# A change to a kernel

A Trainium2 kernel in Tile for eight cores. Each change is traced through the code before it is run; then its result is given, and at the end why.

## The inputs

From the reference program:

~~~python
kernel_name = 'mk_xattn_ffn_d2_seqx_r4_dc2b4e'
~~~

The reference program's inputs, by name, type and shape, before any split over the cores:

~~~text
x: bfloat16 [8, 256, 256]
ctx_1024: bfloat16 [8, 256, 256]
L0_xattn_Wq: bfloat16 [256, 256]
L0_xattn_bq: bfloat16 [256]
L0_xattn_Wk: bfloat16 [256, 256]
L0_xattn_bk: bfloat16 [256]
L0_xattn_Wv: bfloat16 [256, 256]
L0_xattn_bv: bfloat16 [256]
L0_xattn_Wo: bfloat16 [256, 256]
L0_xattn_bo: bfloat16 [256]
L0_ffn_router_weight: bfloat16 [8, 256]
L0_ffn_w1: bfloat16 [8, 512, 256]
L0_ffn_w2: bfloat16 [8, 256, 256]
L1_xattn_Wq: bfloat16 [256, 256]
L1_xattn_bq: bfloat16 [256]
L1_xattn_Wk: bfloat16 [256, 256]
L1_xattn_bk: bfloat16 [256]
L1_xattn_Wv: bfloat16 [256, 256]
L1_xattn_bv: bfloat16 [256]
L1_ffn_router_w: bfloat16 [8, 256]
L1_ffn_actor_w1: bfloat16 [50, 256]
L1_ffn_actor_b1: bfloat16 [50]
L1_ffn_actor_w2: bfloat16 [6, 50]
L1_ffn_actor_b2: bfloat16 [6]
L1_ffn_gate_w: bfloat16 [8, 672, 256]
L1_ffn_up_w: bfloat16 [8, 672, 256]
L1_ffn_down_w: bfloat16 [8, 256, 672]
~~~

## The kernel

This version passes the check below.

~~~python
import concourse.bass as bass
from concourse import mybir
from concourse.masks import make_identity
BF = mybir.dt.bfloat16
H16 = mybir.dt.float16
F = mybir.dt.float32
A = mybir.ActivationFunctionType
AX = mybir.AxisListType
OP = mybir.AluOpType
EPS = 1e-5
RG = [list(range(8))]
def input_shard_spec():
    b = ("core_a", "core_b", "hbm")
    return {"x": (b, None, None), "ctx_1024": (b, None, None)}
def kernel(tc, ins, outs):
    nc = tc.nc
    from contextlib import ExitStack
    with ExitStack() as es:
        cst = es.enter_context(tc.sbuf_pool(name="cst", bufs=1))
        class Stream:
            pass
        S = []
        for t in range(2):
            st = Stream()
            st.t = t
            st.wk = es.enter_context(tc.sbuf_pool(name=f"wk{t}", bufs=1))
            st.wk4 = es.enter_context(tc.sbuf_pool(name=f"wq{t}", bufs=4))
            st.wk8 = es.enter_context(tc.sbuf_pool(name=f"wr{t}", bufs=7))
            st.lg = es.enter_context(tc.psum_pool(name=f"plg{t}", bufs=1))
            S.append(st)
        U = [es.enter_context(tc.psum_pool(name=f"pun{i}", bufs=1)) for i in range(4)]
        tr = es.enter_context(tc.psum_pool(name="ptr", bufs=1))
        pfl = es.enter_context(tc.psum_pool(name="pfl", bufs=1))
        es.enter_context(tc.manual_schedule())
        busy = [None, None]
        used = [0, 0, 0, 0, 0]
        def bank(pool, name, dt=F, own2=False):
            if isinstance(pool, int):
                own = [0, 1] if pool == 0 else [2, 3]
                if busy[1 - pool] is None and not own2:
                    own = [0, 1, 2, 3]
                i = min(own, key=lambda j: used[j])
                used[4] += 1
                used[i] = used[4]
                pool = U[i]
            return pool.tile([128, 512 if dt == F else 1024], dt, tag="b", name=name)
        def full(name):
            ap = ins[name]
            return ap[tuple(slice(None) for _ in ap.shape)]
        def fl2(ap):
            return ap.rearrange("p a b -> p (a b)")
        W = {}
        P0, P1 = "L0_xattn_", "L1_xattn_"
        def mkw(key, eng):
            W[key] = cst.tile([128, 3, 256], BF, name=key)
            eng.memset(W[key][:, 2, :], 0.0)
        def loadw(key, bias, eng, eng2):
            t = W[key]
            eng.dma_start(out=t[:, 0:2, :], in_=full(key).rearrange("(k p) n -> p k n", p=128))
            eng2.dma_start(out=t[0:1, 2, :], in_=full(bias).unsqueeze(0))
        ident1 = cst.tile([128, 1], H16, name="ident1")
        nc.gpsimd.memset(ident1[:], 1.0)
        zer = cst.tile([128, 128], H16, name="zer")
        nc.vector.memset(zer[:], 1.0)
        flb = [None]
        def fill(n, cols=128):
            if flb[0] == "off":
                return
            if flb[0] is None:
                flb[0] = bank(pfl, "flb")
            for _ in range(n):
                nc.tensor.matmul(flb[0][:, 0:cols], zer[:], zer[:, 0:cols], start=True, stop=True, skip_group_check=True)
        ident = cst.tile([128, 128], H16, name="ident")
        make_identity(nc, ident[:])
        xb = cst.tile([128, 2, 256], BF, name="xb")
        ctxT = cst.tile([128, 2, 256], BF, name="ctxT")
        nc.sync.dma_start_transpose(out=ctxT[:], in_=full("ctx_1024").rearrange("o s h -> (o s) h"))
        nc.scalar.dma_start(out=xb[:], in_=full("x").rearrange("o (t p) h -> p (o t) h", p=128))
        VA = {}
        for l in range(2):
            S[l].qb = cst.tile([128, 4, 4, 128], H16, name=f"qb{l}")
            nc.vector.memset(S[l].qb[:].rearrange("p a b c -> p (a b c)"), 0.0)
            VA[l] = cst.tile([128, 2, 16, 17], H16, name=f"VA{l}")
            nc.gpsimd.memset(VA[l][:, :, :, 16:17], 1.0)
        for k in ("Wk", "Wq", "Wv", "Wo"):
            mkw(P0 + k, nc.gpsimd)
        loadw(P0 + "Wk", P0 + "bk", nc.scalar, nc.gpsimd)
        loadw(P0 + "Wq", P0 + "bq", nc.scalar, nc.gpsimd)
        loadw(P0 + "Wv", P0 + "bv", nc.sync, nc.gpsimd)
        loadw(P0 + "Wo", P0 + "bo", nc.sync, nc.gpsimd)
        ones = cst.tile([128, 256], BF, name="ones")
        mhalf = cst.tile([128, 1], F, name="mhalf")
        nc.vector.memset(mhalf[:], -0.5)
        QW, KW, KT = {}, {}, {}
        for l in range(2):
            KW[l] = cst.tile([128, 3, 16, 32], BF, name=f"WkP{l}")
            QW[l] = cst.tile([128, 3, 16, 32], BF, name=f"WqP{l}")
        nc.vector.memset(KW[0][:], 0.0)
        nc.vector.memset(QW[0][:], 0.0)
        nc.vector.memset(ones[:], 1.0)
        w1T, w2T, gT, uT, dT = [], [], [], [], []
        w1f = full("L0_ffn_w1").rearrange("e i h -> (e i) h")
        w2f = full("L0_ffn_w2").rearrange("e h i -> (e h) i")
        gf = full("L1_ffn_gate_w").rearrange("e i h -> (e i) h")
        uf = full("L1_ffn_up_w").rearrange("e i h -> (e i) h")
        df = full("L1_ffn_down_w").rearrange("e h i -> (e h) i")
        def ldT(lst, name, shape, src):
            t = cst.tile(shape, BF, name=f"{name}{len(lst)}")
            nc.sync.dma_start_transpose(out=t[:], in_=src)
            lst.append(t)
        for c in range(4):
            ldT(w1T, "w1T", [128, 2, 1024], w1f[c * 1024:(c + 1) * 1024, :])
            if c % 2 == 0:
                ldT(w2T, "w2T", [128, 2, 1024], w2f[c * 512:c * 512 + 1024, :])
        for c in range(4):
            ldT(gT, "gT", [128, 2, 1344], gf[c * 1344:(c + 1) * 1344, :])
            ldT(uT, "uT", [128, 2, 1344], uf[c * 1344:(c + 1) * 1344, :])
            ldT(dT, "dT", [128, 5, 512], df[c * 512:(c + 1) * 512, 0:640])
        def prep_pads(l, eng, nm):
            dst = (KW if nm == "k" else QW)[l]
            eng.tensor_copy(dst[:, :, :, 0:16], W[f"L{l}_xattn_W{nm}"][:].rearrange("p k (h d) -> p k h d", d=16))
            eng.memset(dst[0:1, 2, :, 16:17], 4.0 if nm == "k" else (-3.0, -4.0)[l])
        def kv_k(l, pool, gp, dve=False):
            if gp == 0:
                KT[l] = cst.tile([128, 4, 256], H16, name=f"KT{l}")
            pt = bank(pool, "kps")
            for gi in range(2):
                g = gp * 2 + gi
                for k in range(3):
                    nc.tensor.matmul(pt[:, gi * 256:(gi + 1) * 256], fl2(KW[l][:, k, 4 * g:4 * g + 4, :]), ctxT[:, k, :] if k < 2 else ones[:], start=(k == 0), stop=(k == 2))
                    if gi * 3 + k < 5:
                        yield
            o = fl2(KT[l][:, 2 * gp:2 * gp + 2, :])
            if dve:
                nc.vector.tensor_scalar(out=o, in0=pt[:], scalar1=0.25, scalar2=None, op0=OP.mult)
            else:
                nc.scalar.activation(o, pt[:], A.Copy, scale=0.25)
            yield
        def kv_v(l, pool):
            va = VA[l]
            pt = bank(pool, "vps")
            for kb in range(2):
                for k in range(3):
                    nc.tensor.matmul(pt[:, kb * 256:(kb + 1) * 256], ctxT[:, k, kb * 128:(kb + 1) * 128] if k < 2 else ones[:, 0:128], W[f"L{l}_xattn_Wv"][:, k, :], start=(k == 0), stop=(k == 2))
                    if kb * 3 + k < 5:
                        yield
            nc.vector.tensor_copy(va[:, :, :, 0:16], pt[:].rearrange("p (k h d) -> p k h d", k=2, d=16))
            yield
        def kv1():
            flb[0] = "off"
            yield from kv_k(1, pfl, 0, True)
            yield from kv_k(1, pfl, 1, True)
            yield from kv_v(1, pfl)
            flb[0] = None
            yield
            prep_router()
            yield
            while True:
                fill(2)
                yield
        tab = ["exp"]
        tiny = cst.tile([128, 1], F, name="tiny")
        def table(name):
            if tab[0] != name:
                nc.scalar.activation(tiny[:], mhalf[:], A.Exp if name == "exp" else A.Silu)
                tab[0] = name
        def evac(o, i, dve):
            if dve:
                nc.vector.tensor_copy(o, i)
            else:
                nc.scalar.activation(o, i, A.Copy)
        rcs = cst.tile([128, 2, 2, 16], F, name="rcs")
        flag = cst.tile([1, 1], mybir.dt.int32, name="flag")
        def safe():
            ok = cst.tile([128, 2, 2, 16], F, name="ok")
            okl = cst.tile([128, 2, 2, 16], F, name="okl")
            for l, lo, hi in ((0, 0.005, 6e4), (1, 0.005, 6e4)):
                nc.vector.tensor_scalar(out=okl[:, l], in0=rcs[:, l], scalar1=1 / hi, scalar2=None, op0=OP.is_gt)
                nc.vector.scalar_tensor_tensor(out=ok[:, l], in0=rcs[:, l], scalar=1 / lo, in1=okl[:, l], op0=OP.is_lt, op1=OP.mult)
            yield
            om = cst.tile([128, 1], F, name="om")
            nc.vector.tensor_reduce(out=om[:], in_=ok[:].rearrange("p a b c -> p (a b c)"), axis=AX.X, op=OP.min)
            omh = cst.tile([128, 1], H16, name="omh")
            nc.vector.tensor_copy(omh[:], om[:])
            yield
            flb[0] = "off"
            fp = bank(pfl, "flagps")
            nc.tensor.matmul(fp[0:1, 0:1], omh[:], ident1[:], start=True, stop=True)
            yield
            nc.vector.tensor_scalar(out=flag[:], in0=fp[0:1, 0:1], scalar1=-1.0, scalar2=128.0, op0=OP.mult, op1=OP.add)
            yield
        def g_max(l, s):
            nm = s.wk.tile([128, 16, 32], H16, name="nm")
            nc.vector.memset(nm[:], 0.0)
            q1 = s.wk.tile([128, 512], F, name="q1")
            nc.vector.tensor_copy(q1[:], s.qps[:])
            for h in range(16):
                sb = bank(s.t, "smax")
                nc.tensor.matmul(sb[:, 0:256], s.qb[:, h // 4, h % 4, :], KT[l][:, h // 4, :], start=True, stop=True)
                nc.vector.tensor_reduce(out=nm[:, h, 16:17], in_=sb[:, 0:256], axis=AX.X, op=OP.max, negate=True)
                yield 0.6
            pt = bank(tr, "nmT", H16)
            for g in range(4):
                nc.tensor.transpose(pt[:, g * 128:(g + 1) * 128], fl2(nm[:, 4 * g:4 * g + 4, :]), ident[:])
            nc.vector.tensor_tensor(out=q1[:], in0=q1[:], in1=pt[:, 0:512], op=OP.add)
            spread(s, q1, True)
            yield 0.6
        def g_ln(s, src, tag, dve=False, tb=None):
            wk = s.wk
            st = wk.tile([128, 6], F, name="st")
            mv = wk.tile([128, 2], F, name="mv")
            nc.vector.bn_stats(st[:], src)
            yield 0.45
            nc.vector.bn_aggr(mv[:], st[:])
            rstd = wk.tile([128, 1], F, name="rstd")
            nc.vector.tensor_scalar(out=mv[:, 1:2], in0=mv[:, 1:2], scalar1=EPS, scalar2=None, op0=OP.add)
            nc.gpsimd.tensor_tensor(out=rstd[:], in0=mv[:, 1:2], in1=mhalf[:], op=OP.pow)
            yield 0.95
            xn = wk.tile([128, 256], H16, name="xn")
            nc.vector.tensor_scalar(out=xn[:], in0=src, scalar1=mv[:, 0:1], scalar2=rstd[:], op0=OP.subtract, op1=OP.mult)
            yield 0.4
            pt = bank(tb or tr, "xTps", H16)
            for k in range(2):
                nc.tensor.transpose(pt[:, k * 128:(k + 1) * 128], xn[:, k * 128:(k + 1) * 128], ident[:])
            s.hT = wk.tile([128, 2, 128], H16, name="hT" + tag)
            evac(fl2(s.hT[:]), pt[:, 0:256], dve)
            yield 0.7
        def spread(s, ps, dve):
            for j in range(4):
                r = slice(32 * j, 32 * j + 32)
                evac(s.qb[r, :, j, :], ps[r, 0:512].rearrange("p (g t) -> p g t", t=128), j % 2 == 0 if dve is None else dve)
        def g_q(l, s, dve=None):
            qps = bank(tr, "qps")
            for g in range(4):
                for k in range(3):
                    nc.tensor.matmul(qps[:, g * 128:(g + 1) * 128], fl2(QW[l][:, k, 4 * g:4 * g + 4, :]), s.hT[:, k, :] if k < 2 else ones[:, 0:128], start=(k == 0), stop=(k == 2))
            s.qps = qps
            spread(s, qps, dve)
            yield 1.4
        def g_attn(l, s, ahead, side=None, npc=3):
            ops = s.ops = bank(s.lg, "ops")
            sbs = {}
            def scores(b):
                g, kb = b // 2, b % 2
                sb = sbs[b] = bank(s.t, "st", own2=(l == 1))
                nc.tensor.matmul(sb[:], KT[l][:, g, kb * 128:(kb + 1) * 128], s.qb[:, g, :, :].rearrange("p j t -> p (j t)"), start=True, stop=True)
            for b in range(ahead):
                scores(b)
            yield 0.4
            for b in range(8):
                g, kb = b // 2, b % 2
                E = s.wk4.tile([128, 4, 128], H16, name="E")
                nc.scalar.activation(fl2(E[:]), sbs[b][:], A.Exp)
                if b + ahead < 8:
                    scores(b + ahead)
                elif busy[1 - s.t] is None:
                    fill(4)
                if side is not None:
                    for _ in range(npc):
                        next(side, None)
                elif busy[1 - s.t] is None:
                    fill(2)
                for j in range(4):
                    h = 4 * g + j
                    nc.tensor.matmul(ops[:, h * 17:h * 17 + 17], E[:, j, :], VA[l][:, kb, h, :], start=(b == 0 and j == 0), stop=(kb == 1), skip_group_check=True)
                yield 0.5
        def g_norm(l, s, src, dve=False):
            wk = s.wk
            ov = s.ops[:, 0:272].rearrange("p (h d) -> p h d", d=17)
            rc = rcs[:, l, s.t, :]
            nc.vector.reciprocal(rc, ov[:, :, 16])
            yield 0.3
            rcb = rc.unsqueeze(2).to_broadcast([128, 16, 16])
            xo = wk.tile([128, 256], F, name=f"xo{l}")
            cx = wk.tile([128, 256], H16 if l == 0 else F, name=f"cx{l}")
            nc.vector.tensor_tensor(out=cx[:].rearrange("p (h d) -> p h d", d=16), in0=ov[:, :, 0:16], in1=rcb, op=OP.mult)
            if l == 0:
                yield 0.5
                pt = bank(tr, "cTps", H16)
                for k in range(2):
                    nc.tensor.transpose(pt[:, k * 128:(k + 1) * 128], cx[:, k * 128:(k + 1) * 128], ident[:])
                cT = wk.tile([128, 2, 128], H16, name="cT")
                evac(fl2(cT[:]), pt[:, 0:256], dve)
                yield 0.8
                po = bank(tr, "wops")
                for k in range(3):
                    nc.tensor.matmul(po[:, 0:256], cT[:, k, :] if k < 2 else ones[:, 0:128], W["L0_xattn_Wo"][:, k, :], start=(k == 0), stop=(k == 2))
                nc.vector.tensor_tensor(out=xo[:], in0=po[:, 0:256], in1=src, op=OP.add)
                yield 0.8
            else:
                nc.vector.tensor_tensor(out=xo[:], in0=cx[:], in1=src, op=OP.add)
                yield 0.8
            s.x = xo[:]
        rT, aT, dL = [], {}, []
        tri = cst.tile([128, 8, 8], F, name="tri")
        rwn = cst.tile([8, 2, 256], BF, name="rwn")
        aw1n = cst.tile([50, 256], BF, name="aw1n")
        aw2n = cst.tile([6, 50], BF, name="aw2n")
        dn = cst.tile([128, 2, 8, 32], BF, name="dn")
        identb = cst.tile([128, 128], BF, name="identb")
        b1z = cst.tile([128, 56], BF, name="b1z")
        def loads2():
            g = nc.gpsimd
            g.dma_start(out=rwn[:, 0, :], in_=full("L0_ffn_router_weight"))
            g.dma_start(out=rwn[:, 1, :], in_=full("L1_ffn_router_w"))
            g.dma_start(out=aw1n[:], in_=full("L1_ffn_actor_w1"))
            g.dma_start(out=aw2n[:], in_=full("L1_ffn_actor_w2"))
            for k in "kvq":
                mkw(P1 + "W" + k, g)
                loadw(P1 + "W" + k, P1 + "b" + k, g, g)
            g.memset(tri[:], 0.0)
            for e in range(1, 8):
                g.memset(tri[:, e, 0:e], 1.0)
            g.memset(KW[1][:], 0.0)
            prep_pads(1, g, "k")
            g.memset(QW[1][:], 0.0)
            g.memset(b1z[:], 0.0)
        def loads3():
            g = nc.gpsimd
            prep_pads(1, g, "q")
            for b in range(2):
                g.dma_start(out=dn[:, b], in_=df[:, 640:672].rearrange("(e b p) i -> b p e i", b=2, p=128)[b])
            g.dma_start(out=b1z[0:1, 0:50], in_=full("L1_ffn_actor_b1").unsqueeze(0))
            g.dma_start(out=b1z[0:1, 50:56], in_=full("L1_ffn_actor_b2").unsqueeze(0))
        def prep_router():
            pt = bank(tr, "rwps", BF)
            for l in range(2):
                for k in range(2):
                    nc.tensor.transpose(pt[:, (2 * l + k) * 8:(2 * l + k) * 8 + 8], rwn[:, l, k * 128:(k + 1) * 128], identb[0:8, 0:8])
            for k in range(2):
                nc.tensor.transpose(pt[:, 64 + 64 * k:64 + 64 * k + 50], aw1n[:, k * 128:(k + 1) * 128], identb[0:50, 0:50])
            nc.tensor.transpose(pt[0:50, 256:262], aw2n[:], identb[0:6, 0:6])
            r = cst.tile([128, 4, 8], BF, name="rT")
            nc.vector.tensor_copy(fl2(r[:]), pt[:, 0:32])
            rT.append(r)
            a1 = cst.tile([128, 2, 50], BF, name="a1T")
            nc.vector.tensor_copy(a1[:], pt[:, 64:192].rearrange("p (k a) -> p k a", k=2)[:, :, 0:50])
            a2 = cst.tile([50, 6], BF, name="a2T")
            nc.vector.tensor_scalar(out=a2[:], in0=pt[0:50, 256:262], scalar1=0.5, scalar2=None, op0=OP.mult)
            aT["1"], aT["2"] = a1, a2
        def prep_dl():
            pt = bank(tr, "dlps", BF)
            for gq in range(2):
                for b in range(2):
                    nc.tensor.transpose(pt[:, (gq * 2 + b) * 128:(gq * 2 + b) * 128 + 128], fl2(dn[:, b, 4 * gq:4 * gq + 4, :]), identb[:])
            d = cst.tile([128, 2, 256], BF, name="dL")
            nc.vector.tensor_copy(fl2(d[:]), pt[:, 0:512])
            dL.append(d)
        def bcast(s):
            sch = s.wk.tile([128, 8], H16, name="sch")
            nc.vector.tensor_copy(sch[:], s.sc[:])
            yield
            sb8 = s.wk.tile([128, 8, 128], H16, name="sb8")
            for hf in range(2):
                bp = bank(tr, "bps")
                for ei in range(4):
                    nc.tensor.matmul(bp[:, ei * 128:(ei + 1) * 128], sch[:, hf * 4 + ei:hf * 4 + ei + 1].to_broadcast([128, 128]), ident[:], start=True, stop=True)
                nc.scalar.activation(fl2(sb8[:, hf * 4:hf * 4 + 4, :]), bp[:], A.Copy)
                yield
            s.sb8 = sb8
            yield
        def g_router(l, s):
            wk, hT = s.wk, s.hT
            lp = bank(tr, "lps")
            for k in range(2):
                nc.tensor.matmul(lp[:, 0:8], hT[:, k, :], rT[0][:, 2 * l + k, :], start=(k == 0), stop=(k == 1))
            lg = wk.tile([128, 8], F, name="lg")
            nc.vector.tensor_copy(lg[:], lp[:, 0:8])
            yield
            if l == 1:
                ap = bank(tr, "aps")
                for k in range(2):
                    nc.tensor.matmul(ap[0:50, 0:128], aT["1"][:, k, :], hT[:, k, :], start=(k == 0), stop=False)
                nc.tensor.matmul(ap[0:50, 0:128], b1z[:, 0:50], ones[:, 0:128], start=False, stop=True)
            m8 = wk.tile([128, 1], F, name="m8")
            nc.vector.tensor_reduce(out=m8[:], in_=lg[:], axis=AX.X, op=OP.max)
            gt = wk.tile([128, 8, 8], F, name="gt")
            eq = wk.tile([128, 8, 8], F, name="eq")
            lj = lg[:].unsqueeze(1).to_broadcast([128, 8, 8])
            le = lg[:].unsqueeze(2).to_broadcast([128, 8, 8])
            nc.vector.tensor_tensor(out=eq[:], in0=lj, in1=le, op=OP.is_equal)
            nc.vector.tensor_tensor(out=gt[:], in0=lj, in1=le, op=OP.is_gt)
            nc.gpsimd.tensor_tensor(out=eq[:], in0=eq[:], in1=tri[:], op=OP.mult)
            nc.gpsimd.tensor_tensor(out=gt[:], in0=gt[:], in1=eq[:], op=OP.add)
            ld = wk.tile([128, 8], F, name="ld")
            nc.vector.tensor_scalar(out=ld[:], in0=lg[:], scalar1=m8[:], scalar2=None, op0=OP.subtract)
            yield
            th = wk.tile([128, 8], F, name="th")
            nc.scalar.activation(th[:], ld[:], A.Tanh, scale=0.5)
            if l == 1:
                ax = wk.tile([50, 128], F, name="ax")
                nc.vector.tensor_copy(ax[:], ap[0:50, 0:128])
                a2 = wk.tile([50, 128], F, name="a2")
                nc.gpsimd.tensor_tensor(out=a2[:], in0=ax[:], in1=ax[:], op=OP.mult)
                nc.gpsimd.tensor_scalar(out=a2[:], in0=a2[:], scalar1=0.044715, scalar2=1.0, op0=OP.mult, op1=OP.add)
                nc.gpsimd.tensor_tensor(out=a2[:], in0=a2[:], in1=ax[:], op=OP.mult)
            yield
            dd = wk.tile([128, 8], F, name="dd")
            rk = wk.tile([128, 8], F, name="rk")
            nc.vector.tensor_scalar(out=dd[:], in0=th[:], scalar1=-1.0, scalar2=1.0, op0=OP.mult, op1=OP.add)
            nc.vector.tensor_reduce(out=rk[:], in_=gt[:], axis=AX.X, op=OP.add)
            nc.vector.reciprocal(dd[:], dd[:])
            yield
            ex = wk.tile([128, 8], F, name="ex")
            nc.vector.scalar_tensor_tensor(out=ex[:], in0=th[:], scalar=1.0, in1=dd[:], op0=OP.add, op1=OP.mult)
            cb = wk.tile([128, 8], F, name="cb")
            sm = wk.tile([128, 1], F, name="sm")
            rsm = wk.tile([128, 1], F, name="rsm")
            sc = wk.tile([128, 8], F, name="sc")
            if l == 0:
                yield
                nc.vector.scalar_tensor_tensor(out=cb[:], in0=rk[:], scalar=1.5, in1=ex[:], op0=OP.is_lt, op1=OP.mult)
                yield
                nc.vector.tensor_reduce(out=sm[:], in_=cb[:], axis=AX.X, op=OP.add)
                nc.vector.reciprocal(rsm[:], sm[:])
                nc.vector.tensor_scalar(out=sc[:], in0=cb[:], scalar1=rsm[:], scalar2=None, op0=OP.mult)
                s.sc = sc
                yield from bcast(s)
                return
            nc.scalar.activation(a2[:], a2[:], A.Tanh, scale=0.7978845608028654)
            yield
            nc.vector.tensor_reduce(out=sm[:], in_=ex[:], axis=AX.X, op=OP.add)
            ag = wk.tile([50, 128], H16, name="ag")
            nc.vector.scalar_tensor_tensor(out=ag[:], in0=a2[:], scalar=1.0, in1=ax[:], op0=OP.add, op1=OP.mult)
            al = wk.tile([128, 8], F, name="al")
            nc.gpsimd.memset(al[:], -1e30)
            nc.vector.reciprocal(rsm[:], sm[:])
            yield
            ap = bank(tr, "alps")
            nc.tensor.matmul(ap[:, 0:6], ag[:], aT["2"][:], start=True, stop=False)
            nc.tensor.matmul(ap[:, 0:6], ones[:, 0:128], b1z[:, 50:56], start=False, stop=True)
            yield
            nc.vector.tensor_scalar(out=al[:, 0:6], in0=ap[:, 0:6], scalar1=-30.0, scalar2=30.0, op0=OP.max, op1=OP.min)
            yield
            mx = wk.tile([128, 8], F, name="mx")
            mi = wk.tile([128, 8], mybir.dt.uint32, name="mi")
            nc.vector.max(mx[:], al[:])
            nc.vector.max_index(mi[:], mx[:], al[:])
            yield
            kf = wk.tile([128, 1], F, name="kf")
            nc.vector.tensor_copy(kf[:], mi[:, 0:1])
            nc.vector.scalar_tensor_tensor(out=cb[:], in0=rk[:], scalar=kf[:], in1=ex[:], op0=OP.is_le, op1=OP.mult)
            nc.vector.tensor_scalar(out=sc[:], in0=cb[:], scalar1=rsm[:], scalar2=None, op0=OP.mult)
            s.sc = sc
            yield from bcast(s)
            scr = wk.tile([128, 8, 32], H16, name="scr")
            nc.gpsimd.tensor_copy(scr[:], sc[:].unsqueeze(2).to_broadcast([128, 8, 32]))
            yield
            yield
            bp = bank(tr, "bp")
            for gq in range(2):
                nc.tensor.matmul(bp[:, gq * 128:gq * 128 + 128], fl2(scr[:, 4 * gq:4 * gq + 4, :]), ident[:], start=True, stop=True)
            yield
            s.sbc = wk.tile([128, 256], H16, name="sbc")
            nc.scalar.activation(s.sbc[:], bp[:, 0:256], A.Copy)
        def mgu(l, e, b):
            if l == 0:
                c = (e % 2) * 512 + b * 128
                w = w1T[e // 2]
                return [w[:, k, c:c + 128] for k in range(2)], [w[:, k, c + 256:c + 384] for k in range(2)], w2T[e // 4][:, b, (e % 4) * 256:(e % 4) * 256 + 256]
            c, ei = e // 2, e % 2
            o = ei * 672 + b * 128
            return [gT[c][:, k, o:o + 128] for k in range(2)], [uT[c][:, k, o:o + 128] for k in range(2)], dT[c][:, b, ei * 256:ei * 256 + 256]
        def act(s_, ps, tanh):
            a = s_.wk8.tile([128, 256], H16, name="a")
            s = s_.wk4.tile([128, 256], H16, name="s")
            if not tanh:
                nc.scalar.activation(s[:], ps[:, 0:256], A.Silu)
                nc.vector.tensor_tensor(out=a[:], in0=s[:], in1=ps[:, 256:512], op=OP.mult)
            else:
                nc.scalar.activation(s[:], ps[:, 0:256], A.Tanh, scale=0.5)
                p = s_.wk4.tile([128, 256], H16, name="p")
                nc.vector.scalar_tensor_tensor(out=p[:], in0=s[:], scalar=1.0, in1=ps[:, 0:256], op0=OP.add, op1=OP.mult)
                nc.vector.scalar_tensor_tensor(out=a[:], in0=p[:], scalar=0.5, in1=ps[:, 256:512], op0=OP.mult, op1=OP.mult)
            return a
        def g_units(l, s, dst):
            hT, src = s.hT, s.x
            rg = g_router(l, s)
            next(rg)
            nbk = 2 if l == 0 else 5
            s.sc = s.sb8 = None
            blocks = [(e, b) for e in range(8) for b in range(nbk)]
            nu = len(blocks) // 2
            As, wss = {}, {}
            todo, pend = [], []
            y = []
            def scale(u):
                a, e0, e1 = As[u], blocks[2 * u][0], blocks[2 * u + 1][0]
                sb = s.sb8[:, e0:e0 + 1, :].to_broadcast([128, 2, 128]) if e0 == e1 else s.sb8[:, e0:e1 + 1, :]
                a2 = s.wk8.tile([128, 2, 128], H16, name="a2s")
                nc.gpsimd.tensor_tensor(out=a2[:], in0=a[:].rearrange("p (b t) -> p b t", b=2), in1=sb, op=OP.mult)
                As[u] = a2
            def down(u):
                if not y:
                    y.append(bank(s.lg, "y"))
                for ii in range(2):
                    nc.tensor.matmul(y[0][:, 0:256], As[u][:, ii, :], wss[u][ii][2], start=(u == 0 and ii == 0), stop=(l == 0 and u == nu - 1 and ii == 1))
            for u in range(nu):
                ps = bank(s.t, "gu")
                ws = wss[u] = [mgu(l, *blocks[2 * u + ii]) for ii in range(2)]
                for wi in range(2):
                    for ii in range(2):
                        c = wi * 256 + ii * 128
                        for k in range(2):
                            nc.tensor.matmul(ps[:, c:c + 128], ws[ii][wi][k], hT[:, k, :], start=(k == 0), stop=(k == 1))
                As[u] = act(s, ps, tab[0] == "exp")
                next(rg, None)
                for _ in range(2):
                    if pend and (len(pend) > 2 or len(todo) > 4):
                        down(pend.pop(0))
                if s.sb8 is not None:
                    for _ in range(2):
                        if len(todo) > 0:
                            scale(todo[0])
                            pend.append(todo.pop(0))
                todo.append(u)
                yield (0.8 if l == 0 else 0.7)
                if s.sb8 is None:
                    next(rg, None)
            for _ in rg:
                pass
            if l == 1:
                ps = bank(s.t, "gul")
                for gq in range(2):
                    for ei in range(4):
                        e = 4 * gq + ei
                        c, o = e // 2, (e % 2) * 672 + 640
                        r = slice(32 * ei, 32 * ei + 32)
                        for wi, w in enumerate((gT, uT)):
                            sl = slice(wi * 256 + gq * 128, wi * 256 + gq * 128 + 128)
                            for k in range(2):
                                nc.tensor.matmul(ps[r, sl], w[c][:, k, o:o + 32], hT[:, k, :], start=(k == 0), stop=(k == 1), tile_position=(0, 32 * ei), skip_group_check=True)
                a = act(s, ps, tab[0] == "exp")
            for u in todo:
                scale(u)
                pend.append(u)
            if l == 1:
                a2 = s.wk.tile([128, 256], H16, name="aL")
                nc.vector.tensor_tensor(out=a2[:], in0=a[:], in1=s.sbc[:], op=OP.mult)
            for u in pend:
                down(u)
            if l == 1:
                for gq in range(2):
                    nc.tensor.matmul(y[0][:, 0:256], a2[:, gq * 128:gq * 128 + 128], dL[0][:, gq, :], start=False, stop=(gq == 1))
            nc.vector.tensor_tensor(out=dst, in0=y[0][:, 0:256], in1=src, op=OP.add)
            s.x = dst
            yield 0.8
        mine = cst.tile([128, 2, 256], BF, name="mine")
        every = cst.tile([128, 8, 512], BF, name="every")
        def wide(s, g):
            busy[s.t] = "wide"
            yield from g
            busy[s.t] = None
        def chain(s, g):
            for d in g:
                if busy[1 - s.t] is None:
                    fill(int(NFC * d))
                yield d
        NFC = 10
        def seg(*gens):
            clk = [0.0] * len(gens)
            live = [True] * len(gens)
            while live[0]:
                i = min((i for i in range(len(gens)) if live[i]), key=lambda i: clk[i])
                try:
                    clk[i] += next(gens[i])
                except StopIteration:
                    live[i] = False
        def cat(*gens):
            for g in gens:
                yield from g() if callable(g) else g
        def slow(g):
            for _ in g:
                yield 1.5
        def do(f):
            def g():
                f()
                return
                yield
            return g
        A_, B_ = S
        fill(70)
        lnA, lnB = g_ln(A_, xb[:, 0, :], "a", True), g_ln(B_, xb[:, 1, :], "a", True, B_.lg)
        next(lnA)
        next(lnB)
        next(lnA)
        next(lnB)
        prep_pads(0, nc.vector, "k")
        next(lnA)
        for _ in kv_k(0, U[0], 0):
            pass
        next(lnA)
        prep_pads(0, nc.vector, "q")
        for _ in kv_k(0, U[1], 1):
            pass
        next(lnB)
        for _ in kv_v(0, U[2]):
            pass
        for _ in g_q(0, A_):
            pass
        loads2()
        next(lnB)
        nc.vector.tensor_copy(identb[:], ident[:])
        fill(8)
        def rest():
            for _ in range(2):
                yield
            prep_router()
        x2 = [s.wk.tile([128, 256], F, name="x2") for s in S]
        g = wide(A_, g_attn(0, A_, 3))
        next(g)
        for _ in g_q(0, B_, True):
            pass
        for _ in g:
            pass
        ca = cat(lambda: chain(A_, g_norm(0, A_, xb[:, 0, :], True)), lambda: chain(A_, g_ln(A_, A_.x, "m", True)))
        cb_ = wide(B_, g_attn(0, B_, 3, kv1()))
        seg(cb_, ca)
        table("silu")
        loads3()
        cb_ = cat(lambda: chain(B_, g_norm(0, B_, xb[:, 1, :])), lambda: chain(B_, g_ln(B_, B_.x, "m")))
        seg(ca, cb_)
        ua = wide(A_, g_units(0, A_, x2[0][:]))
        seg(ua, cb_)
        for _ in cb_:
            pass
        ca = cat(lambda: chain(A_, g_ln(A_, A_.x, "a")), do(lambda: table("exp")), lambda: chain(A_, g_q(1, A_)), lambda: wide(A_, g_attn(1, A_, 2)),
                 lambda: chain(A_, g_norm(1, A_, A_.x)), do(prep_dl), lambda: chain(A_, g_ln(A_, A_.x, "m")))
        ub = wide(B_, g_units(0, B_, x2[1][:]))
        seg(ub, ca)
        cb_ = cat(lambda: chain(B_, g_ln(B_, B_.x, "a")), lambda: chain(B_, g_q(1, B_)), lambda: wide(B_, g_attn(1, B_, 2)),
                  do(lambda: table("silu")), lambda: chain(B_, g_norm(1, B_, B_.x)), lambda: chain(B_, g_ln(B_, B_.x, "m")))
        seg(ca, cb_)
        ua = wide(A_, g_units(1, A_, mine[:, 0, :]))
        sf = safe()
        seg(cb_, ua)
        ub = wide(B_, g_units(1, B_, mine[:, 1, :]))
        seg(ub, ua, slow(sf))
        for _ in ua:
            pass
        fv = nc.values_load(flag[0:1, 0:1], min_val=0, max_val=128)
        with tc.If(fv > 0):
            busy[0] = busy[1] = "again"
            tab[0] = "exp"
            for s in S:
                s.x = xb[:, s.t, :]
                for l in range(2):
                    dst = x2[s.t][:] if l == 0 else mine[:, s.t, :]
                    for f in (lambda: g_ln(s, s.x, "a"), lambda: g_q(l, s), lambda: g_max(l, s), lambda: g_attn(l, s, 1),
                              lambda: g_norm(l, s, s.x), lambda: g_ln(s, s.x, "m"), lambda: g_units(l, s, dst)):
                        for _ in f():
                            pass
        mf = mine[:].rearrange("p t h -> p (t h)")
        with tc.collective(replica_groups=RG, shared_outs=[every[:]], sems=1) as cc:
            (recv,) = cc.sems
            inc = cc.remote_dma_broadcast_einops(every[:], mf, remote_sem=recv, repeat="R p f -> S p R f")
            cc.wait_inc(recv, inc, acquire=[every[:]])
        o = outs[0][:, :, :].rearrange("r (t p) h -> p r t h", p=128)
        ev = every[:].rearrange("p r (t h) -> p r t h", t=2)
        for t in range(2):
            (nc.sync if t == 0 else nc.scalar).dma_start(out=o[:, :, t, :], in_=ev[:, :, t, :])
~~~

## The check

Each version is built for the chip and then run in the instruction-level simulator with its race detector on. The run must end, and the outputs must be finite and agree with the reference within bounds. A version can fail by a data race, a semaphore race, a deadlock, NaN or inf, wrong values, a read of memory that it has not written, or a refusal by the build. The simulator fills memory that was never written with NaN and refuses most reads of bytes that still belong to an earlier tile. Tile gives a tile its slot at its first write; tiles of one tag take their slots in the order in which the code first writes them, while other ready work may be reordered; a deadlock over slots is found when the kernel is built. The race detector takes semaphore waits and drains, with what follows from them, as order. Queue order serves between TensorE's matmuls and transposes, except in the row-tile case below; on another engine it does not order a compute instruction's write after an earlier compute instruction's read, whatever the distance. It also counts as data races, when nothing orders them, two engines on one PSUM bank and 32-partition quadrant, reads included; two matmuls from different row tiles of one tiling mode into one bank and quadrant; and two Pool instructions in which different Q7 cores both read or both write the same 16 partitions, the cores being counted from each operand's start partition. A wait on an engine's compute instruction covers its earlier compute instructions. Most reads of SBUF or PSUM bytes last written under another tensor's name are refused, padding included.

## Change 1, to the kernel above

~~~diff
--- before.py
+++ after.py
@@ -148,16 +148,15 @@
             yield
         def kv1():
             flb[0] = "off"
-            yield from kv_k(1, pfl, 0, True)
-            yield from kv_k(1, pfl, 1, True)
+            for gp in range(2):
+                yield from kv_k(1, pfl, gp, True)
+                for _ in range(3):
+                    yield
             yield from kv_v(1, pfl)
             flb[0] = None
             yield
             prep_router()
             yield
-            while True:
-                fill(2)
-                yield
         tab = ["exp"]
         tiny = cst.tile([128, 1], F, name="tiny")
         def table(name):
@@ -196,7 +195,7 @@
             nc.vector.tensor_copy(q1[:], s.qps[:])
             for h in range(16):
                 sb = bank(s.t, "smax")
-                nc.tensor.matmul(sb[:, 0:256], s.qb[:, h // 4, h % 4, :], KT[l][:, h // 4, :], start=True, stop=True)
+                nc.tensor.matmul(sb[:, 0:256], s.qb[:, h % 4, h // 4, :], KT[l][:, h // 4, :], start=True, stop=True)
                 nc.vector.tensor_reduce(out=nm[:, h, 16:17], in_=sb[:, 0:256], axis=AX.X, op=OP.max, negate=True)
                 yield 0.6
             pt = bank(tr, "nmT", H16)
@@ -205,6 +204,11 @@
             nc.vector.tensor_tensor(out=q1[:], in0=q1[:], in1=pt[:, 0:512], op=OP.add)
             spread(s, q1, True)
             yield 0.6
+        trb = [False]
+        def take():
+            while trb[0]:
+                yield 0.15
+            trb[0] = True
         def g_ln(s, src, tag, dve=False, tb=None):
             wk = s.wk
             st = wk.tile([128, 6], F, name="st")
@@ -215,55 +219,74 @@
             rstd = wk.tile([128, 1], F, name="rstd")
             nc.vector.tensor_scalar(out=mv[:, 1:2], in0=mv[:, 1:2], scalar1=EPS, scalar2=None, op0=OP.add)
             nc.gpsimd.tensor_tensor(out=rstd[:], in0=mv[:, 1:2], in1=mhalf[:], op=OP.pow)
-            yield 0.95
+            yield 1.15
             xn = wk.tile([128, 256], H16, name="xn")
             nc.vector.tensor_scalar(out=xn[:], in0=src, scalar1=mv[:, 0:1], scalar2=rstd[:], op0=OP.subtract, op1=OP.mult)
-            yield 0.4
+            yield 0.45
+            if tb is None:
+                yield from take()
             pt = bank(tb or tr, "xTps", H16)
             for k in range(2):
                 nc.tensor.transpose(pt[:, k * 128:(k + 1) * 128], xn[:, k * 128:(k + 1) * 128], ident[:])
+            yield 0.3
             s.hT = wk.tile([128, 2, 128], H16, name="hT" + tag)
             evac(fl2(s.hT[:]), pt[:, 0:256], dve)
-            yield 0.7
+            if tb is None:
+                trb[0] = False
+            yield 0.4
         def spread(s, ps, dve):
             for j in range(4):
                 r = slice(32 * j, 32 * j + 32)
-                evac(s.qb[r, :, j, :], ps[r, 0:512].rearrange("p (g t) -> p g t", t=128), j % 2 == 0 if dve is None else dve)
+                evac(s.qb[r, j, :, :].rearrange("p g t -> p (g t)"), ps[r, 0:512], j % 2 == 0 if dve is None else dve)
         def g_q(l, s, dve=None):
+            yield from take()
             qps = bank(tr, "qps")
             for g in range(4):
                 for k in range(3):
                     nc.tensor.matmul(qps[:, g * 128:(g + 1) * 128], fl2(QW[l][:, k, 4 * g:4 * g + 4, :]), s.hT[:, k, :] if k < 2 else ones[:, 0:128], start=(k == 0), stop=(k == 2))
             s.qps = qps
+            yield 0.9
             spread(s, qps, dve)
-            yield 1.4
+            trb[0] = False
+            yield 1.3
         def g_attn(l, s, ahead, side=None, npc=3):
             ops = s.ops = bank(s.lg, "ops")
             sbs = {}
             def scores(b):
                 g, kb = b // 2, b % 2
                 sb = sbs[b] = bank(s.t, "st", own2=(l == 1))
-                nc.tensor.matmul(sb[:], KT[l][:, g, kb * 128:(kb + 1) * 128], s.qb[:, g, :, :].rearrange("p j t -> p (j t)"), start=True, stop=True)
+                nc.tensor.matmul(sb[:].rearrange("p (j t) -> p j t", j=4), KT[l][:, g, kb * 128:(kb + 1) * 128], s.qb[:, :, g, :], start=True, stop=True)
             for b in range(ahead):
                 scores(b)
             yield 0.4
+            Es = {}
+            def av(b):
+                g, kb = b // 2, b % 2
+                for j in range(4):
+                    h = 4 * g + j
+                    nc.tensor.matmul(ops[:, h * 17:h * 17 + 17], Es[b][:, j, :], VA[l][:, kb, h, :], start=(b == 0 and j == 0), stop=(kb == 1), skip_group_check=True)
             for b in range(8):
-                g, kb = b // 2, b % 2
-                E = s.wk4.tile([128, 4, 128], H16, name="E")
-                nc.scalar.activation(fl2(E[:]), sbs[b][:], A.Exp)
+                Es[b] = s.wk4.tile([128, 4, 128], H16, name="E")
+                nc.scalar.activation(fl2(Es[b][:]), sbs[b][:], A.Exp)
+                if b:
+                    av(b - 1)
                 if b + ahead < 8:
                     scores(b + ahead)
                 elif busy[1 - s.t] is None:
                     fill(4)
                 if side is not None:
                     for _ in range(npc):
-                        next(side, None)
+                        if next(side, "end") == "end":
+                            fill(1)
                 elif busy[1 - s.t] is None:
                     fill(2)
-                for j in range(4):
-                    h = 4 * g + j
-                    nc.tensor.matmul(ops[:, h * 17:h * 17 + 17], E[:, j, :], VA[l][:, kb, h, :], start=(b == 0 and j == 0), stop=(kb == 1), skip_group_check=True)
                 yield 0.5
+            for _ in side or ():
+                pass
+            if busy[1 - s.t] is None:
+                fill(6)
+            av(7)
+            yield 0.3
         def g_norm(l, s, src, dve=False):
             wk = s.wk
             ov = s.ops[:, 0:272].rearrange("p (h d) -> p h d", d=17)
@@ -276,17 +299,23 @@
             nc.vector.tensor_tensor(out=cx[:].rearrange("p (h d) -> p h d", d=16), in0=ov[:, :, 0:16], in1=rcb, op=OP.mult)
             if l == 0:
                 yield 0.5
+                yield from take()
                 pt = bank(tr, "cTps", H16)
                 for k in range(2):
                     nc.tensor.transpose(pt[:, k * 128:(k + 1) * 128], cx[:, k * 128:(k + 1) * 128], ident[:])
+                yield 0.3
                 cT = wk.tile([128, 2, 128], H16, name="cT")
                 evac(fl2(cT[:]), pt[:, 0:256], dve)
-                yield 0.8
+                trb[0] = False
+                yield 0.4
+                yield from take()
                 po = bank(tr, "wops")
                 for k in range(3):
                     nc.tensor.matmul(po[:, 0:256], cT[:, k, :] if k < 2 else ones[:, 0:128], W["L0_xattn_Wo"][:, k, :], start=(k == 0), stop=(k == 2))
+                yield 0.5
                 nc.vector.tensor_tensor(out=xo[:], in0=po[:, 0:256], in1=src, op=OP.add)
-                yield 0.8
+                trb[0] = False
+                yield 0.5
             else:
                 nc.vector.tensor_tensor(out=xo[:], in0=cx[:], in1=src, op=OP.add)
                 yield 0.8
@@ -323,7 +352,7 @@
             g.dma_start(out=b1z[0:1, 0:50], in_=full("L1_ffn_actor_b1").unsqueeze(0))
             g.dma_start(out=b1z[0:1, 50:56], in_=full("L1_ffn_actor_b2").unsqueeze(0))
         def prep_router():
-            pt = bank(tr, "rwps", BF)
+            pt = bank(pfl, "rwps", BF)
             for l in range(2):
                 for k in range(2):
                     nc.tensor.transpose(pt[:, (2 * l + k) * 8:(2 * l + k) * 8 + 8], rwn[:, l, k * 128:(k + 1) * 128], identb[0:8, 0:8])
@@ -339,7 +368,8 @@
             nc.vector.tensor_scalar(out=a2[:], in0=pt[0:50, 256:262], scalar1=0.5, scalar2=None, op0=OP.mult)
             aT["1"], aT["2"] = a1, a2
         def prep_dl():
-            pt = bank(tr, "dlps", BF)
+            flb[0] = None
+            pt = bank(pfl, "dlps", BF)
             for gq in range(2):
                 for b in range(2):
                     nc.tensor.transpose(pt[:, (gq * 2 + b) * 128:(gq * 2 + b) * 128 + 128], fl2(dn[:, b, 4 * gq:4 * gq + 4, :]), identb[:])
@@ -352,23 +382,22 @@
             yield
             sb8 = s.wk.tile([128, 8, 128], H16, name="sb8")
             for hf in range(2):
-                bp = bank(tr, "bps")
+                bp = bank(s.lg, "bps")
                 for ei in range(4):
                     nc.tensor.matmul(bp[:, ei * 128:(ei + 1) * 128], sch[:, hf * 4 + ei:hf * 4 + ei + 1].to_broadcast([128, 128]), ident[:], start=True, stop=True)
                 nc.scalar.activation(fl2(sb8[:, hf * 4:hf * 4 + 4, :]), bp[:], A.Copy)
                 yield
-            s.sb8 = sb8
-            yield
+            return sb8
         def g_router(l, s):
             wk, hT = s.wk, s.hT
-            lp = bank(tr, "lps")
+            lp = bank(s.lg, "lps")
             for k in range(2):
                 nc.tensor.matmul(lp[:, 0:8], hT[:, k, :], rT[0][:, 2 * l + k, :], start=(k == 0), stop=(k == 1))
             lg = wk.tile([128, 8], F, name="lg")
             nc.vector.tensor_copy(lg[:], lp[:, 0:8])
             yield
             if l == 1:
-                ap = bank(tr, "aps")
+                ap = bank(s.lg, "aps")
                 for k in range(2):
                     nc.tensor.matmul(ap[0:50, 0:128], aT["1"][:, k, :], hT[:, k, :], start=(k == 0), stop=False)
                 nc.tensor.matmul(ap[0:50, 0:128], b1z[:, 0:50], ones[:, 0:128], start=False, stop=True)
@@ -415,7 +444,7 @@
                 nc.vector.reciprocal(rsm[:], sm[:])
                 nc.vector.tensor_scalar(out=sc[:], in0=cb[:], scalar1=rsm[:], scalar2=None, op0=OP.mult)
                 s.sc = sc
-                yield from bcast(s)
+                s.sb8 = yield from bcast(s)
                 return
             nc.scalar.activation(a2[:], a2[:], A.Tanh, scale=0.7978845608028654)
             yield
@@ -426,7 +455,7 @@
             nc.gpsimd.memset(al[:], -1e30)
             nc.vector.reciprocal(rsm[:], sm[:])
             yield
-            ap = bank(tr, "alps")
+            ap = bank(s.lg, "alps")
             nc.tensor.matmul(ap[:, 0:6], ag[:], aT["2"][:], start=True, stop=False)
             nc.tensor.matmul(ap[:, 0:6], ones[:, 0:128], b1z[:, 50:56], start=False, stop=True)
             yield
@@ -442,17 +471,18 @@
             nc.vector.scalar_tensor_tensor(out=cb[:], in0=rk[:], scalar=kf[:], in1=ex[:], op0=OP.is_le, op1=OP.mult)
             nc.vector.tensor_scalar(out=sc[:], in0=cb[:], scalar1=rsm[:], scalar2=None, op0=OP.mult)
             s.sc = sc
-            yield from bcast(s)
+            sb8 = yield from bcast(s)
             scr = wk.tile([128, 8, 32], H16, name="scr")
             nc.gpsimd.tensor_copy(scr[:], sc[:].unsqueeze(2).to_broadcast([128, 8, 32]))
             yield
             yield
-            bp = bank(tr, "bp")
+            bp = bank(s.lg, "bp")
             for gq in range(2):
                 nc.tensor.matmul(bp[:, gq * 128:gq * 128 + 128], fl2(scr[:, 4 * gq:4 * gq + 4, :]), ident[:], start=True, stop=True)
             yield
             s.sbc = wk.tile([128, 256], H16, name="sbc")
             nc.scalar.activation(s.sbc[:], bp[:, 0:256], A.Copy)
+            s.sb8 = sb8
         def mgu(l, e, b):
             if l == 0:
                 c = (e % 2) * 512 + b * 128
@@ -461,14 +491,19 @@
             c, ei = e // 2, e % 2
             o = ei * 672 + b * 128
             return [gT[c][:, k, o:o + 128] for k in range(2)], [uT[c][:, k, o:o + 128] for k in range(2)], dT[c][:, b, ei * 256:ei * 256 + 256]
-        def act(s_, ps, tanh):
-            a = s_.wk8.tile([128, 256], H16, name="a")
+        def sig(s_, ps, tanh):
             s = s_.wk4.tile([128, 256], H16, name="s")
             if not tanh:
                 nc.scalar.activation(s[:], ps[:, 0:256], A.Silu)
+            else:
+                nc.scalar.activation(s[:], ps[:, 0:256], A.Tanh, scale=0.5)
+            return s, ps, tanh
+        def mul(s_, spt):
+            s, ps, tanh = spt
+            a = s_.wk8.tile([128, 256], H16, name="a")
+            if not tanh:
                 nc.vector.tensor_tensor(out=a[:], in0=s[:], in1=ps[:, 256:512], op=OP.mult)
             else:
-                nc.scalar.activation(s[:], ps[:, 0:256], A.Tanh, scale=0.5)
                 p = s_.wk4.tile([128, 256], H16, name="p")
                 nc.vector.scalar_tensor_tensor(out=p[:], in0=s[:], scalar=1.0, in1=ps[:, 0:256], op0=OP.add, op1=OP.mult)
                 nc.vector.scalar_tensor_tensor(out=a[:], in0=p[:], scalar=0.5, in1=ps[:, 256:512], op0=OP.mult, op1=OP.mult)
@@ -481,14 +516,14 @@
             s.sc = s.sb8 = None
             blocks = [(e, b) for e in range(8) for b in range(nbk)]
             nu = len(blocks) // 2
-            As, wss = {}, {}
+            As, wss, sg = {}, {}, {}
             todo, pend = [], []
             y = []
-            def scale(u):
+            def scale(u, eng=nc.gpsimd):
                 a, e0, e1 = As[u], blocks[2 * u][0], blocks[2 * u + 1][0]
                 sb = s.sb8[:, e0:e0 + 1, :].to_broadcast([128, 2, 128]) if e0 == e1 else s.sb8[:, e0:e1 + 1, :]
                 a2 = s.wk8.tile([128, 2, 128], H16, name="a2s")
-                nc.gpsimd.tensor_tensor(out=a2[:], in0=a[:].rearrange("p (b t) -> p b t", b=2), in1=sb, op=OP.mult)
+                eng.tensor_tensor(out=a2[:], in0=a[:].rearrange("p (b t) -> p b t", b=2), in1=sb, op=OP.mult)
                 As[u] = a2
             def down(u):
                 if not y:
@@ -503,7 +538,9 @@
                         c = wi * 256 + ii * 128
                         for k in range(2):
                             nc.tensor.matmul(ps[:, c:c + 128], ws[ii][wi][k], hT[:, k, :], start=(k == 0), stop=(k == 1))
-                As[u] = act(s, ps, tab[0] == "exp")
+                sg[u] = sig(s, ps, tab[0] == "exp")
+                if u:
+                    As[u - 1] = mul(s, sg[u - 1])
                 next(rg, None)
                 for _ in range(2):
                     if pend and (len(pend) > 2 or len(todo) > 4):
@@ -513,10 +550,13 @@
                         if len(todo) > 0:
                             scale(todo[0])
                             pend.append(todo.pop(0))
-                todo.append(u)
-                yield (0.8 if l == 0 else 0.7)
+                if u:
+                    todo.append(u - 1)
+                yield 0.65
                 if s.sb8 is None:
                     next(rg, None)
+            As[nu - 1] = mul(s, sg[nu - 1])
+            todo.append(nu - 1)
             for _ in rg:
                 pass
             if l == 1:
@@ -530,9 +570,9 @@
                             sl = slice(wi * 256 + gq * 128, wi * 256 + gq * 128 + 128)
                             for k in range(2):
                                 nc.tensor.matmul(ps[r, sl], w[c][:, k, o:o + 32], hT[:, k, :], start=(k == 0), stop=(k == 1), tile_position=(0, 32 * ei), skip_group_check=True)
-                a = act(s, ps, tab[0] == "exp")
+                a = mul(s, sig(s, ps, tab[0] == "exp"))
             for u in todo:
-                scale(u)
+                scale(u, nc.vector)
                 pend.append(u)
             if l == 1:
                 a2 = s.wk.tile([128, 256], H16, name="aL")
@@ -590,6 +630,7 @@
         for _ in kv_k(0, U[0], 0):
             pass
         next(lnA)
+        next(lnA)
         prep_pads(0, nc.vector, "q")
         for _ in kv_k(0, U[1], 1):
             pass
@@ -599,6 +640,7 @@
         for _ in g_q(0, A_):
             pass
         loads2()
+        next(lnB)
         next(lnB)
         nc.vector.tensor_copy(identb[:], ident[:])
         fill(8)
@@ -614,7 +656,7 @@
         for _ in g:
             pass
         ca = cat(lambda: chain(A_, g_norm(0, A_, xb[:, 0, :], True)), lambda: chain(A_, g_ln(A_, A_.x, "m", True)))
-        cb_ = wide(B_, g_attn(0, B_, 3, kv1()))
+        cb_ = wide(B_, g_attn(0, B_, 3, kv1(), 4))
         seg(cb_, ca)
         table("silu")
         loads3()
~~~

### Trace

**Step 1. Hunks in order.**
- `kv1`: three idle yields after each `kv_k`; the endless fill tail goes.
- `g_max`, `spread`, `scores`: `qb` [128,4,4,128] is indexed (j,g,t) instead of (g,j,t).
- `take`/`trb`: a Python flag around the one-bank pool `tr`, in `g_ln`, `g_q` and `g_norm`; the fill and the evacuation are split by a yield.
- `g_attn`: `av(b-1)` runs after exp b; `E` tiles live longer; `npc` is 4 for stream B.
- `prep_router`, `prep_dl`: move from `tr` to `pfl`.
- `bcast`, `g_router`: `bps`, `lps`, `aps`, `alps`, `bp` move to `s.lg`; `sb8` is published later.
- `act` becomes `sig` and `mul`, with `mul(u-1)` after `sig(u)`, so gate/up banks live across a yield. Tail scales go to VectorE.
- Main: one extra `next(lnA)` and one extra `next(lnB)`.

**Step 2. `qb` layout.** `spread` writes `s.qb[r, j, :, :]` from `ps[r, 0:512]`, whose columns are (g,t). Head 4g+j sits in partitions 32j..32j+31, columns g·128.. of `qps`, so it lands at qb[32j.., j, g, t]. `scores` streams `s.qb[:, :, g, :]`, 4×128 columns in order (j,t), into `sb[:]` seen as (j,t). The exp output `E[:, j, :]` therefore still holds head 4g+j. `g_max` uses `[h % 4, h // 4]`, the same cell. The other partitions keep the zero memset. The move is consistent.

**Step 3. `kv1` and `pfl`.** Calls of `next(side)`: 6+3, 6+3 and 6 yields make 24. Call 25 sets `flb[0] = None`, call 26 runs `prep_router`, and call 27 ends. With `npc=4`, b=6 covers calls 25 to 28. Is an old fill tile written after `rwps`? `flb[0]` was "off", then None, and no fill lies between calls 25 and 26, so call 27's `fill(1)` makes a fresh tile after `rwps`, which `prep_router` has fully read. The generator yields None, so `== "end"` is true only when it is exhausted. `prep_dl` sets `flb[0] = None` first, which retires the old tile likewise. `safe` later sets "off".

**Step 4. `trb`.** Can a holder be parked while another generator is drained in a plain loop? Start-up: lnA's fourth next takes it, its fifth frees it, and then `g_q(0, A_)` takes and frees it. lnB passes `B_.lg`, so it neither takes nor frees. lnB's three later nexts are `xn`, transposes, evacuation, so `hT` exists before `g_q(0, B_)`. In each `seg`, a waiter yields 0.15 and the holder's clock comes round. `for _ in cb_` follows a `seg` whose other member, `g_units`, never takes. In the `If` block everything is sequential and every take has its release. No endless loop.

**Step 5. `s.lg`, one slot.** `y` also lives there. Could `y` open before `bp` is finished? `down` needs `pend`, `pend` needs `s.sb8`, and for l=1 `s.sb8 = sb8` now comes after the copy of `bp` to `sbc`. For l=0 it follows the second `bps` copy. `lps` is read into `lg` before `aps`; `aps` is read into `ax` before `alps`. `ops` is read by `g_norm` before `lps`. The order in the one slot is clean.

**Step 6. Tag `a`, seven slots, l=1.** The router yields 15 times before `sb8`, so the 16th next sets it. The first next precedes the loop and unit k makes numbers 2k+2 and 2k+3, so number 16 is the middle of u=7. By then `mul` has made tiles for 0..6, exactly seven. `scale(0)` and `scale(1)` follow at once, and `mul(7)` comes in u=8. It fits without one to spare. For `a2s`: u=8 downs 0 and 1, u=9 leaves pend 2..5, u=10 onward holds at most four, and the tail reaches five. For l=0 `sb8` arrives at u=4 with four `a` tiles. `s` has four slots and lives for two units; `E` holds two of four.

**Step 7. Gate/up banks held across a yield.** This is the serious question. A unit stream may take all four `U` banks while the other is not wide, and now keeps ps(u) until its next step. Could the other stream's first tile in that bank be written before `mul(u)` is emitted? The rotation is found from `used`.

A attn 0, B attn 0 and A units 0 each take eight in the order 0,1,2,3. B units 0 then puts u=7 in bank 3. `ca` reaches attention at 0.45+1.15+0.45+0.3+0.4+0.9+1.3 = 4.95, while `ub` stands at 5.2 with ps(7) pending. A's scores use `own2`, banks 0 and 1; ps(4) and ps(5) there have been multiplied. No clash.

**Step 8. Second transition.** In `seg(ca, cb_)`, `ca` ends at 7.15 and B has done b=0..3. In `seg(cb_, ua)`, B's last scores take banks 2 (t=0) and 3 (t=0.5). A's u=0..3 take 0,1,0,1. B stops being wide at 2.3. Then u=4 at 2.6 takes bank 2, u5 3, u6 0, u7 1, u8 2, and u9 at 5.85 bank 3. `cb_` ends at 6.15, before u10 at 6.5, with ps(9) pending in bank 3. `ub` starts first: among 2 and 3 the older is 2, whose ps(8) was read by `mul(8)` in u9. Then `ua` runs u10 in bank 0 or 1 and emits `mul(9)`, before B's u=1 takes bank 3. This closes too, by the rotation and the clocks. A units 0 and the `If` block have no such overlap.

**Step 9. Within one stream on two banks.** ps(u+1) reuses ps(u-1)'s bank, and `mul(u-1)` was emitted in unit u. `gul` comes after `mul(nu-1)`. Attention with `ahead` 2 on two banks refills a bank after its exp; the later `av` reads only `E`.

**Step 10. Operands and order.** The tail `scale` on VectorE reads fp16 SBUF tensors starting at partition 0, which is legal. `bp` and `bps` are evacuated by ScalarE, since the Trainium skill's PSUM page bars GpSimd from PSUM. Tile orders same-tile accesses on one bank, and two live tiles never share one. `av(7)` is emitted inside `g_attn`, before `g_norm` reads `ops`. `down` still starts with u=0 and keeps its start and stop flags.

**Step 11. Forecast.** No fault was found. The riskiest new access is the gate/up bank held over a yield; it is closed by `i = min(own, key=lambda j: used[j])` with the bank phases of steps 7 and 8. Next is tag `a`, exactly full at seven. The version is expected to pass, with a slot deadlock as the residual risk.

Verdict before the run: it passes the check (chance of passing: 84 in 100).

### Result

The version passed the check.

## Why change 1 passed

A near version deadlocked:

~~~text
concourse.bass_interp.DeadlockException: Deadlock detected!
Tile xTps_1635 (needed by I-1636, InstMatmult from kernel.py::223) is waiting for a slot of tag 'b' of pool 'ptr' (bufs=1); all of that tag's slots are held by bp_1623.
If the tiles on a line above must be live at the same time, raise bufs= for their tag or give some of them another tag.
Core 0, ins I-1637, InstMatmult from kernel.py::223 deadlocked waiting for instruction I-1636, InstMatmult from kernel.py::223 to start in instruction I-1637
Core 0, ins I-1639, InstActivation from kernel.py::170 deadlocked waiting for instruction I-1636, InstMatmult from kernel.py::223 to complete in instruction I-1639
[cut]
~~~

From that version to this one (the hunks that bear on the fault; 10 others are left out):

~~~diff
--- before.py
+++ after.py
@@ -205,4 +205,9 @@
             spread(s, q1, True)
             yield 0.6
+        trb = [False]
+        def take():
+            while trb[0]:
+                yield 0.15
+            trb[0] = True
         def g_ln(s, src, tag, dve=False, tb=None):
             wk = s.wk
@@ -219,4 +224,6 @@
             nc.vector.tensor_scalar(out=xn[:], in0=src, scalar1=mv[:, 0:1], scalar2=rstd[:], op0=OP.subtract, op1=OP.mult)
             yield 0.45
+            if tb is None:
+                yield from take()
             pt = bank(tb or tr, "xTps", H16)
             for k in range(2):
@@ -225,4 +232,6 @@
             s.hT = wk.tile([128, 2, 128], H16, name="hT" + tag)
             evac(fl2(s.hT[:]), pt[:, 0:256], dve)
+            if tb is None:
+                trb[0] = False
             yield 0.4
         def spread(s, ps, dve):
@@ -367,14 +383,13 @@
             sb8 = s.wk.tile([128, 8, 128], H16, name="sb8")
             for hf in range(2):
-                bp = bank(tr, "bps")
+                bp = bank(s.lg, "bps")
                 for ei in range(4):
                     nc.tensor.matmul(bp[:, ei * 128:(ei + 1) * 128], sch[:, hf * 4 + ei:hf * 4 + ei + 1].to_broadcast([128, 128]), ident[:], start=True, stop=True)
                 nc.scalar.activation(fl2(sb8[:, hf * 4:hf * 4 + 4, :]), bp[:], A.Copy)
                 yield
-            s.sb8 = sb8
-            yield
+            return sb8
         def g_router(l, s):
             wk, hT = s.wk, s.hT
-            lp = bank(tr, "lps")
+            lp = bank(s.lg, "lps")
             for k in range(2):
                 nc.tensor.matmul(lp[:, 0:8], hT[:, k, :], rT[0][:, 2 * l + k, :], start=(k == 0), stop=(k == 1))
@@ -457,10 +472,10 @@
             nc.vector.tensor_scalar(out=sc[:], in0=cb[:], scalar1=rsm[:], scalar2=None, op0=OP.mult)
             s.sc = sc
-            yield from bcast(s)
+            sb8 = yield from bcast(s)
             scr = wk.tile([128, 8, 32], H16, name="scr")
             nc.gpsimd.tensor_copy(scr[:], sc[:].unsqueeze(2).to_broadcast([128, 8, 32]))
             yield
             yield
-            bp = bank(tr, "bp")
+            bp = bank(s.lg, "bp")
             for gq in range(2):
                 nc.tensor.matmul(bp[:, gq * 128:gq * 128 + 128], fl2(scr[:, 4 * gq:4 * gq + 4, :]), ident[:], start=True, stop=True)
@@ -468,4 +483,5 @@
             s.sbc = wk.tile([128, 256], H16, name="sbc")
             nc.scalar.activation(s.sbc[:], bp[:, 0:256], A.Copy)
+            s.sb8 = sb8
         def mgu(l, e, b):
             if l == 0:
~~~

The rule comes from the message: `xTps_1635` waits for the only slot of pool `ptr`, held by `bp_1623`.

In the near version `bp = bank(tr, "bp")` fills the tile and then yields; the copy into `s.sbc` comes at the next resumption of `g_router`. `s.sb8` was already set inside `bcast`, so `if s.sb8 is None` no longer gave a second `next(rg, None)` per unit.

By the printed clocks, stream A's `bp` is written at u=8 (5.2) and copied at u=9 (5.85). Stream B's `g_ln` emits its transposes at 5.45. Its ScalarE evacuation, likely I-1639, then stands ahead of the `bp` copy in the same queue: transposes wait for `bp`'s release, the copy waits behind the evacuation, a cycle.

Here `bank(s.lg, "bp")` leaves `tr`, so no router tile holds that slot. `s.sb8 = sb8` after the `s.sbc` copy keeps `y`, which shares `s.lg`, from opening while the router still needs it. `take` and `trb[0] = False` keep two streams from holding `tr` across their new yields.

In the first kernel the same `bp` gap existed; by hand count its copy came at 6.3 and B's transposes at 6.4. Only those clocks protected it.

On a chip. No chip run of this version is shown, and a pass in the simulator leaves that open.

The trace in hindsight. The forecast was right. Step 5 decided it: it moves the router tiles to `s.lg` and closes `y` against `bp` through `s.sb8 = sb8`; step 4 closes the `trb` hand-over.

Recounted: 24 `kv1` yields before call 25, 15 router yields with `sb8` on the 16th `next` in u=7, seven `a` tiles, five `a2s` at the tail, clocks 4.95, 5.2, 7.15, 6.15 and 6.5.

The run settles the doubts about slots of `tr`, `s.lg`, tag `a` and the gate/up banks for this emission order only; other clock values are not run. No step rested on left-out lines.

To carry over. When a one-slot PSUM tile is filled before a generator's yield and evacuated after it, list every other stream that can first write a tile of that slot in the gap, using the printed clocks. When such a tile moves to another pool, check what else in that pool can open before its last read.
